# A change to a kernel

A Trainium2 kernel in raw Bass. Each change is traced through the code before it is run; then its result is given, and at the end why.

## The inputs

From the reference program:

~~~python
kernel_name = 'mk_decoder_postln_d1_seqx_r4_02fa18'
~~~

The reference program's inputs, by name, type and shape:

~~~text
x: float32 [32, 256, 256]
ctx_1024: float32 [32, 77, 256]
L0_attn_qkv_w: float32 [48, 256]
L0_attn_qkv_b: float32 [48]
L0_attn_proj_w: float32 [256, 256]
L0_attn_proj_b: float32 [256]
L0_ffn_bn_gamma: float32 [256]
L0_ffn_bn_beta: float32 [256]
L0_ffn_w_q: float32 [2048, 256]
L0_ffn_keys_p: float32 [8, 64, 2, 128]
L0_ffn_down: float32 [16384, 256]
L0_ffn_up: float32 [16384, 256]
~~~

## The kernel

This version passes the check below. Parts that the changes do not touch are left out, as marked.

~~~python
from contextlib import ExitStack
import concourse.bass as bass
from concourse import mybir
F32 = mybir.dt.float32
I32 = mybir.dt.int32
U32 = mybir.dt.uint32
ALU = mybir.AluOpType
ACT = mybir.ActivationFunctionType
AX = mybir.AxisListType
P = 128
BIG = 1e30
TINY = 1e-30
EPS = 1e-5
def decoder_layer(nc, x, xT, ctx_rows_d, ctx_cols_d, wqkvT_d, bqkv_d, projT_d, projb_d, gamma_d, beta_d, wq_d,
                  keysT_d, table_d, out_d):
    NB, S2, C = ctx_rows_d.shape
    T = x.shape[0] // NB
    NT = T // P
    CC = C // P
    HS = wqkvT_d.shape[1] // 3
    NHEAD = C // HS
    TILES = x.shape[0] // P
    KD, NPH, NK = keysT_d.shape
    NH = NPH // 2
    K = 8
    NE, W2 = table_d.shape
    NG = 4
    RG = (S2 + NG - 1) // NG
    RP = NG * RG
    W = T + 1
    SLOTS = 4
    assert NB == P // NG and C == T == 2 * P and W2 == 2 * C and NK == 64 and KD == P and NH == 2 * SLOTS
    ctx = ExitStack()
    with ctx:
        def sb(name, shape, dt=F32):
            return ctx.enter_context(nc.sbuf_tensor(name, shape, dt))
        def sem(name):
            return ctx.enter_context(nc.semaphore(name))
        x1_d = nc.dram_tensor("x1_scratch", (x.shape[0], C), F32, kind="Internal").ap()
        x2_d = nc.dram_tensor("x2_scratch", (x.shape[0], C), F32, kind="Internal").ap()
        dist_d = nc.dram_tensor("dist_scratch", (NB, RP * T), F32, kind="Internal").ap()
        bank = [ctx.enter_context(nc.psum_tensor(f"bank{i}", [P, 512], F32)) for i in range(8)]
        ident = sb("ident", [P, P])
        iota_i = sb("iota_i", [P, T], I32)
        iota = sb("iota", [P, T])
        iota8 = sb("iota8", [P, K])
        causal = sb("causal", [P, NT, P])
        ones = sb("ones", [P, RP])
        fold = sb("fold", [P, NB])
        wqk = sb("wqk", [P, CC, 48])
        wv = sb("wv", [P, CC, HS])
        bias_qk = sb("bias_qk", [48, 1])
        bias_v = sb("bias_v", [P, HS])
        proj = sb("proj", [HS + 1, C])
        gamma = sb("gamma", [P, CC])
        beta = sb("beta", [P, CC])
        keymap = sb("keymap", [P, CC, NPH * NK])
        ctx_rows = sb("ctx_rows", [RP, NB, C])
        ctx_norm = sb("ctx_norm", [RP, NB])
        bn = sb("bn", [P, CC, NB, 6])
        bn_mv = sb("bn_mv", [P, CC, 2])
        bn_scale = sb("bn_scale", [P, CC])
        bn_shift = sb("bn_shift", [P, CC])
        bn_tmp = sb("bn_tmp", [P, CC])
        eps_col = sb("eps_col", [P, 1])
        w_in = sem("w_in")
        wq_in = sem("wq_in")
        ctx_in = sem("ctx_in")
        consts = sem("consts")
        setup_v = sem("setup_v")
        keymap_mm = sem("keymap_mm")
        keymap_done = sem("keymap_done")
        x_in = [sem(f"x_in{i}") for i in range(2)]
        p_in = sem("p_in")
        xT_in = [sem(f"xT_in{i}") for i in range(2)]
        qkv_mm = sem("qkv_mm")
        qk_ready = sem("qk_ready")
        v_ready = sem("v_ready")
        wei_mm = sem("wei_mm")
        weid_ready = sem("weid_ready")
        weio_ready = sem("weio_ready")
        head_mm = sem("head_mm")
        head_ready = sem("head_ready")
        attn_mm = sem("attn_mm")
        sum_done = sem("sum_done")
        var_ready = sem("var_ready")
# ... lines 87 to 96 left out
        dist_out = [sem(f"dist_out{i}") for i in range(2)]
        cost_in = [sem(f"cost_in{g}") for g in range(NG)]
        table_init = sem("table_init")
        path_init = sem("path_init")
# ... lines 101 to 137 left out
        def rest(eng, spare):
            eng.sem_inc(spare, 1)
        def later(b, n):
            return not (isinstance(b, int) and b < n)
        def pipeline(eng, stages, peel, total=NB):
            def step(i, par):
                for stage, lag in stages:
                    if lag is None:
                        stage()
                        continue
                    b = i - lag
                    if not isinstance(b, int) or 0 <= b < total:
                        stage(b, (par + lag) % 2)
            for i in range(peel):
                step(i, i % 2)
            with eng.Fori(peel // 2, total // 2) as j:
                for par in range(2):
                    step(2 * j + par, par)
            for i in range(total, total + max(lag or 0 for _, lag in stages)):
                step(i, i % 2)
        def dmas(b, par):
            return 8 * (b - par) + 16
        with ExitStack() as st:
            def sa(name, shape, dt=F32):
                return st.enter_context(nc.sbuf_tensor(name, shape, dt))
            projT = sa("projT", [HS, C * NHEAD])
            ctx_cols = sa("ctx_cols", [P, CC, NB, S2])
            ctxm2 = sa("ctxm2", [P, 2, CC, RP])
            x_sb = sa("x_sb", [P, 2, NT, C])
            xT_sb = sa("xT_sb", [P, 2, CC, T])
            qT = sa("qT", [HS, 2, T])
            kT = sa("kT", [HS, 2, T])
            v_sb = sa("v_sb", [P, 2, NT, HS])
            weiT = sa("weiT", [P, 2, 3, P])
            headT = sa("headT", [HS + 1, 2, T])
            y1 = sa("y1", [P, 2, NT, C])
            st1 = sa("st1", [P, 2, NT, 6])
# ... lines 175 to 182 left out
            sq_scr = sa("sq_scr", [RP, 8, C])
            ps_qk, ps_v = bank[0][0:48, 0:T], bank[6][:, 0:NT * HS].rearrange("p (t d) -> p t d", t=NT)
            ps_wei = bank[1][:, 0:3 * P].rearrange("p (k t) -> p k t", k=3)
            ps_head = bank[2][0:HS, 0:T]
            ps_attn = bank[3][:, :].rearrange("p (t c) -> p t c", t=NT)
            ps_x1T = bank[4][:, :].rearrange("p (c t) -> p c t", c=CC)
            ps_dist = bank[5][0:RP, 0:T]
            block = st.enter_context(nc.Block())
            xb = x.rearrange("(b t p) c -> b p t c", b=NB, t=NT)
            x1b = x1_d.rearrange("(b t p) c -> b p t c", b=NB, t=NT)
            xTb = xT.rearrange("(k p) (b t) -> b p k t", k=CC, b=NB)
            @block.sync
            def _(sp):
                def one(ap, b):
                    return ap[bass.ds(b, 1)].rearrange("a p t c -> (a p) t c")
                def load_xT(b, par):
                    if isinstance(b, int) and b == 1:
                        for dst, src in ((projT[:, :], projT_d), (proj[HS:HS + 1, :], projb_d),
                                         (gamma[:, :], gamma_d), (beta[:, :], beta_d)):
                            sp.dma_start(dst, src).then_inc(p_in, 16)
                    if isinstance(b, int) and b == 2:
                        sp.wait_ge(consts, 6)
                        sp.dma_start(ctx_rows[0:S2, :, :], ctx_rows_d.rearrange("b s c -> s b c"))\
                            .then_inc(ctx_in, 16)
                        sp.dma_start(ctx_cols[:, :, :, :], ctx_cols_d.rearrange("(k p) b s -> p k b s", k=CC))\
                            .then_inc(ctx_in, 16)
                    if later(b, 2):
                        sp.wait_ge(qkv_mm, b - 1)
                    sp.dma_start(xT_sb[:, par], one(xTb, b)).then_inc(xT_in[par], 16)
                def load_x(b, par):
                    if later(b, 2):
                        sp.wait_ge(sum_done, b - 1)
                    sp.dma_start(x_sb[:, par], one(xb, b)).then_inc(x_in[par], 16)
                def store_x1(b, par):
                    sp.wait_ge(x1_ready, b + 1)
                    sp.dma_start(one(x1b, b), x1_sb[:, par]).then_inc(x1_out[par], 16)
                def store_dist(b, par):
                    sp.wait_ge(root_ready, b + 1)
                    sp.dma_start(dist_d[bass.ds(b, 1)].rearrange("a (i j) -> (a i) j", i=RP),
                                 dist_sb[:, par]).then_inc(dist_out[par], 16)
                for dst, src in ((wqk[:, :, 0:HS], wqkvT_d[:, 0:HS].rearrange("(k p) d -> p k d", k=CC)),
                                 (wqk[:, :, 32:32 + HS], wqkvT_d[:, HS:2 * HS].rearrange("(k p) d -> p k d", k=CC)),
                                 (wv[:, :, :], wqkvT_d[:, 2 * HS:].rearrange("(k p) d -> p k d", k=CC)),
                                 (bias_qk[0:HS, :], bqkv_d[0:HS]), (bias_qk[32:32 + HS, :], bqkv_d[HS:2 * HS]),
                                 (bias_v[:, :], bqkv_d[2 * HS:].rearrange("d a -> a d").to_broadcast([P, HS]))):
                    sp.dma_start(dst, src).then_inc(w_in, 16)
                pipeline(sp, [(load_xT, 0), (load_x, 5), (store_x1, 7), (store_dist, 11)], 14)
                for par in range(2):
                    sp.wait_ge(x1_out[par], 16 * NB // 2)
                    sp.wait_ge(dist_out[par], 16 * NB // 2)
            @block.gpsimd
            def _(pool):
                pool.memset(wqk[:, :, HS:32], 0.0)
                pool.memset(ones[:, :], 1.0)
                pool.memset(headT[:, :, :], 1.0)
                pool.memset(ctxm2[:, :, :, :], 0.0)
                pool.memset(eps_col[:, :], EPS)
                pool.memset(ident[:, :], 0.0)
                pool.memset(causal[:, :, :], 1.0)
                pool.iota(iota_i[:, :], [[1, T]], base=0, channel_multiplier=0)
                pool.drain()
                pool.affine_select(out=ident[:, :], in_=ident[:, :], compare_op=ALU.not_equal, fill=1.0, base=0,
                                   pattern=[[-1, P]], channel_multiplier=1)
                pool.affine_select(out=causal[:, :, :], in_=causal[:, :, :], compare_op=ALU.is_ge, fill=0.0,
                                   base=0, pattern=[[0, NT], [1, P]], channel_multiplier=-1)
                pool.drain()
                pool.memset(ctx_rows[64:RP, :, :], 0.0)
                pool.drain()
                pool.nop().then_inc(consts, 6)
                def squares(b, par):
                    pool.wait_ge(x1T_ready, b + 1)
                    pool.tensor_tensor(x1sq[:, :, :], x1T[:, par], x1T[:, par], ALU.mult)
                    pool.drain()
                    if later(b, 2):
                        pool.wait_ge(dist_mm, b - 1)
                    pool.tensor_tensor(x1sum[:, par, :], x1sq[:, 0, :], x1sq[:, 1, :], ALU.add).then_inc(sq_ready, 1)
                    pool.drain()
                pipeline(pool, [(squares, 0)], 2)
            @block.tensor
            def _(pe):
                def qkv(b, par):
                    pe.wait_ge(xT_in[par], dmas(b, par))
                    if later(b, 1):
                        pe.wait_ge(qk_ready, b)
                        pe.wait_ge(v_ready, b)
                    for c in range(CC):
                        pe.matmul(ps_qk, wqk[:, c, :], xT_sb[:, par, c, :], start=(c == 0), stop=(c == CC - 1))
                    for t in range(NT):
                        for c in range(CC):
                            mm = pe.matmul(ps_v[:, t, :], xT_sb[:, par, c, t * P:(t + 1) * P], wv[:, c, :],
                                           start=(c == 0), stop=(c == CC - 1))
                    mm.then_inc(qkv_mm, 1)
                def wei(b, par):
                    pe.wait_ge(qk_ready, b + 1)
                    if later(b, 1):
                        pe.wait_ge(weio_ready, b)
                    pe.matmul(ps_wei[:, 0, :], kT[:, par, P:T], qT[:, par, P:T], start=True, stop=True)
                    pe.matmul(ps_wei[:, 1:3, :].rearrange("p k t -> p (k t)"), kT[:, par, 0:P], qT[:, par, :],
                              start=True, stop=True).then_inc(wei_mm, 1)
                def head(b, par):
                    pe.wait_ge(v_ready, b + 1)
                    pe.wait_ge(weid_ready, b + 1)
                    pe.wait_ge(weio_ready, b + 1)
                    if later(b, 1):
                        pe.wait_ge(head_ready, b)
                    pe.matmul(ps_head, v_sb[:, par, 0, :], weiT[:, par, 1:3, :].rearrange("p k t -> p (k t)"),
                              start=True, stop=False)
                    pe.matmul(ps_head[:, P:T], v_sb[:, par, 1, :], weiT[:, par, 0, :], start=False, stop=True)\
                        .then_inc(head_mm, 1)
                def attn(b, par):
                    pe.wait_ge(head_ready, b + 1)
                    if later(b, 1):
                        pe.wait_ge(sum_done, b)
                    for t in range(NT):
                        mm = pe.matmul(ps_attn[:, t, :], headT[:, par, t * P:(t + 1) * P], proj[:, :],
                                       start=True, stop=True)
                    mm.then_inc(attn_mm, 1)
                def turn_x1(b, par):
                    pe.wait_ge(x1_ready, b + 1)
                    if later(b, 1):
                        pe.wait_ge(x1T_ready, b)
                    for c in range(CC):
                        for t in range(NT):
                            mm = pe.transpose(ps_x1T[:, c, t * P:(t + 1) * P], x1_sb[:, par, t, c * P:(c + 1) * P],
                                              ident[:, :])
                    mm.then_inc(x1T_mm, 1)
                def dist(b, par):
                    pe.wait_ge(ctxm2_ready, b + 1)
                    pe.wait_ge(x1T_ready, b + 1)
                    if later(b, 1):
                        pe.wait_ge(dist_ready, b)
                    for c in range(CC):
                        pe.matmul(ps_dist, ctxm2[:, par, c, :], x1T[:, par, c, :], start=(c == 0), stop=False)
                    pe.wait_ge(sq_ready, b + 1)
                    pe.matmul(ps_dist, ones[:, :], x1sum[:, par, :], start=False, stop=True).then_inc(dist_mm, 1)
                pe.wait_ge(consts, 6)
                pe.wait_ge(w_in, 16 * 6)
                pe.wait_ge(setup_v, 1)
                pipeline(pe, [(qkv, 0), (wei, 1), (head, 2), (attn, 3), (turn_x1, 6), (dist, 7)], 10)
            @block.scalar
            def _(act):
                def qk(b, par):
                    act.wait_ge(qkv_mm, b + 1)
                    if later(b, 2):
                        act.wait_ge(wei_mm, b - 1)
                    act.activation(qT[:, par, :], ps_qk[0:HS, :], ACT.Identity, bias=bias_qk[0:HS, :])
                    act.activation(kT[:, par, :], ps_qk[32:32 + HS, :], ACT.Identity, bias=bias_qk[32:32 + HS, :])\
                        .then_inc(qk_ready, 1)
                def wei_off(b, par):
                    act.wait_ge(weid_ready, b + 1)
                    act.wait_ge(wei_mm, b + 1)
                    if later(b, 2):
                        act.wait_ge(head_mm, b - 1)
                    act.activation(weiT[:, par, 2, :], ps_wei[:, 2, :], ACT.Copy).then_inc(weio_ready, 1)
                def x1_cols(b, par):
                    act.wait_ge(x1T_mm, b + 1)
                    if later(b, 2):
                        act.wait_ge(dist_mm, b - 1)
                        act.wait_ge(sq_ready, b - 1)
                    act.activation(x1T[:, par], ps_x1T[:, :, :], ACT.Copy).then_inc(x1T_ready, 1)
                def ctx_scale(b, par):
                    if not later(b, 1):
                        act.wait_ge(ctx_in, 32)
                    if later(b, 2):
                        act.wait_ge(dist_mm, b - 1)
                    rest(act, act_rests)
                    act.activation(ctxm2[:, par, :, 0:S2],
                                   ctx_cols[:, :, bass.ds(b, 1), :].rearrange("p k a s -> p k (a s)"),
                                   ACT.Copy, scale=-2.0).then_inc(ctxm2_ready, 1)
                def head(b, par):
                    act.wait_ge(head_mm, b + 1)
                    if later(b, 2):
                        act.wait_ge(attn_mm, b - 1)
                    act.activation(headT[0:HS, par, :], ps_head, ACT.Copy).then_inc(head_ready, 1)
                def std(b, par):
                    act.wait_ge(var_ready, b + 1)
                    act.activation(sd1[:, par, :], mv1[:, par, :, 1], ACT.Sqrt, bias=eps_col[:, :])\
                        .then_inc(std_ready, 1)
                def root(b, par):
                    act.wait_ge(dist_ready, b + 1)
                    act.activation(dist_sb[:, par, :], dist_sb[:, par, :], ACT.Sqrt).then_inc(root_ready, 1)
                act.wait_ge(consts, 6)
                act.wait_ge(w_in, 96)
                pipeline(act, [(qk, 0), (head, 2), (std, 4), (wei_off, 1), (ctx_scale, 6), (x1_cols, 6), (root, 9)], 12)
            @block.vector
            def _(dve):
                def v(b, par):
                    dve.wait_ge(qkv_mm, b + 1)
                    if later(b, 2):
                        dve.wait_ge(head_mm, b - 1)
                    dve.tensor_tensor(v_sb[:, par], ps_v, bias_v[:, None, :].to_broadcast([P, NT, HS]), ALU.add)\
                        .then_inc(v_ready, 1)
                def wei_diag(b, par):
                    dve.wait_ge(wei_mm, b + 1)
                    if later(b, 2):
                        dve.wait_ge(head_mm, b - 1)
                    dve.tensor_tensor(weiT[:, par, 0:2, :], ps_wei[:, 0:2, :], causal[:, :, :], ALU.mult)\
                        .then_inc(weid_ready, 1)
                def dist(b, par):
                    dve.wait_ge(dist_mm, b + 1)
                    if later(b, 2):
                        dve.wait_ge(dist_out[par], dmas(b, par) - 16)
                    dve.tensor_scalar(dist_sb[:, par, :], ps_dist, ctx_norm[:, bass.ds(b, 1)], TINY, ALU.add, ALU.max)\
                        .then_inc(dist_ready, 1)
                def residual(b, par):
                    dve.wait_ge(attn_mm, b + 1)
                    dve.wait_ge(x_in[par], dmas(b, par))
                    dve.tensor_tensor(y1[:, par], ps_attn, x_sb[:, par], ALU.add).then_inc(sum_done, 1)
                def recip(b, par):
                    dve.wait_ge(std_ready, b + 1)
                    dve.reciprocal(rs1[:, par, :], sd1[:, par, :])
                def settle():
                    dve.drain()
                def stats(b, par):
                    for t in range(NT):
                        dve.bn_stats(out=st1[:, par, t, :], in_=y1[:, par, t, :])
                def aggr(b, par):
                    for t in range(NT):
                        last = dve.bn_aggr(out=mv1[:, par, t, :], in_=st1[:, par, t, :])
                    last.then_inc(var_ready, 1)
                def scale(b, par):
                    if later(b, 2):
                        dve.wait_ge(x1_out[par], dmas(b, par) - 16)
                        dve.wait_ge(x1T_mm, b - 1)
                    for t in range(NT):
                        last = dve.tensor_scalar(x1_sb[:, par, t, :], y1[:, par, t, :], mv1[:, par, t, 0:1],
                                                 rs1[:, par, t:t + 1], ALU.subtract, ALU.mult)
                    last.then_inc(x1_ready, 1)
                def norms(b, par):
                    if not later(b, 1):
                        dve.wait_ge(ctx_in, 32)
                    if isinstance(b, int) and b < NB // 8:
                        for k in range(8 * b, 8 * b + 8):
                            dve.tensor_tensor_reduce(out=sq_scr[:, k % 8, :], in0=ctx_rows[:, k, :],
                                                     in1=ctx_rows[:, k, :], scale=1.0, scalar=0.0, op0=ALU.mult,
                                                     op1=ALU.add, accum_out=ctx_norm[:, k:k + 1])
                dve.wait_ge(consts, 6)
                dve.wait_ge(w_in, 96)
                dve.wait_ge(p_in, 64)
                dve.tensor_copy(iota[:, :], iota_i[:, :])
                dve.tensor_copy(iota8[:, :], iota_i[:, 0:K])
                dve.tensor_reduce(fold[:, :], ident[:, :].rearrange("p (g b) -> p b g", g=NG), AX.X, ALU.add)
                dve.tensor_reduce(proj[0:HS, :], projT[:, :].rearrange("d (c h) -> d c h", h=NHEAD), AX.X, ALU.add)\
                    .then_inc(setup_v, 1)
                pipeline(dve, [(residual, 4), (recip, 5), (dist, 8), (v, 0), (wei_diag, 1), (settle, None), (norms, 2),
                               (stats, 4), (scale, 5), (settle, None), (aggr, 4)], 10)
        with ExitStack() as st:
            def sw(name, shape, dt=F32):
                return st.enter_context(nc.sbuf_tensor(name, shape, dt))
            cost = sw("cost", [P, RG * T])
            acc = sw("acc", [P, (RG + 1) * W])
            best = sw("best", [P, RG * T])
            is_left = sw("is_left", [P, RG * T])
            entry = sw("entry", [P, RG * T])
            picked = sw("picked", [P, 2, T])
            path = sw("path", [P, RG + 1])
            lo_hi = sw("lo_hi", [P, 2, RP])
            bounds = sw("bounds", [RP, 2, NB])
            wq_rows = sw("wq_rows", [P, NPH, C])
            keysT = sw("keysT", [P, NPH, NK])
            above = sw("above", [S2, 2, T])
            mask = sw("mask", [S2, 2, T])
            x1_sb = sw("x1_again", [P, 2, NT, C])
            y2 = sw("y2", [P, 2, NT, C])
# ... lines 447 to 451 left out
            x2_sb = sw("x2_sb", [P, 2, NT, C])
            ps_bounds = bank[0][0:RP, 0:2 * NB].rearrange("p (a b) -> p a b", a=2)
            ps_warp = [bank[1 + i][:, :].rearrange("p (t c) -> p t c", t=NT) for i in range(2)]
            ps_x2T = [bank[3 + i][:, :].rearrange("p (c t) -> p c t", c=CC) for i in range(2)]
            ps_key = [bank[4 + i] for i in range(4)]
            x1b = x1_d.rearrange("(b t p) c -> b p t c", b=NB, t=NT)
            x2b = x2_d.rearrange("(b t p) c -> b p t c", b=NB, t=NT)
            acc3 = acc[:, :].rearrange("p (r w) -> p r w", w=W)
            block = st.enter_context(nc.Block())
            @block.sync
            def _(sp):
                for g in range(NG):
                    sp.dma_start(cost[NB * g:NB * (g + 1), :], dist_d[:, RG * T * g:RG * T * (g + 1)])\
                        .then_inc(cost_in[g], 16)
                sp.dma_start(keysT[:, :, :], keysT_d).then_inc(wq_in, 16)
                sp.dma_start(wq_rows[:, :, :], wq_d.rearrange("(g d) c -> d g c", g=NPH)).then_inc(wq_in, 16)
                def one(ap, b):
                    return ap[bass.ds(b, 1)].rearrange("a p t c -> (a p) t c")
                def load(b, par):
                    if later(b, 2):
                        sp.wait_ge(sum2_done, b - 1)
                    sp.dma_start(x1_sb[:, par], one(x1b, b)).then_inc(x1_in[par], 16)
                def store(b, par):
                    sp.wait_ge(x2_ready, b + 1)
                    sp.dma_start(one(x2b, b), x2_sb[:, par]).then_inc(x2_out[par], 16)
                pipeline(sp, [(load, 0), (store, 5)], 6)
                for par in range(2):
                    sp.wait_ge(x2_out[par], 16 * NB // 2)
            @block.gpsimd
            def _(pool):
                pool.memset(acc[:, :], BIG)
                pool.drain()
                pool.memset(acc[0:NB, 0:1], 0.0)
                pool.memset(best[:, :], BIG)
                pool.memset(lo_hi[:, :, :], 0.0)
                pool.memset(path[:, :], 0.0)
                pool.drain()
                pool.nop().then_inc(table_init, 1)
            @block.scalar
            def _(act):
                act.wait_ge(keymap_mm, 1)
                for i in range(4):
                    kc = act.activation(keymap[:, i // 2, (i % 2) * 512:(i % 2 + 1) * 512], ps_key[i][:, :], ACT.Copy)
                kc.then_inc(keymap_done, 1)
                act.wait_ge(bounds_mm, 1)
                act.activation(bounds[:, :, :], ps_bounds, ACT.Copy).then_inc(bounds_ready, 1)
                def std(b, par):
                    act.wait_ge(var2_ready, b + 1)
                    act.activation(sd2[:, par, :], mv2[:, par, :, 1], ACT.Sqrt, bias=eps_col[:, :])\
                        .then_inc(std2_ready, 1)
                def norm(b, par):
                    act.wait_ge(shift2_ready, b + 1)
                    if later(b, 2):
                        act.wait_ge(x2_out[par], dmas(b, par) - 16)
                        act.wait_ge(x2T_mm, b - 1)
                    for t in range(NT):
                        last = act.activation(x2_sb[:, par, t, :], y2[:, par, t, :], ACT.Identity,
                                              scale=rs2[:, par, t:t + 1], bias=nb2[:, par, t:t + 1])
                    last.then_inc(x2_ready, 1)
                pipeline(act, [(norm, 3), (std, 2)], 6)
                act.wait_ge(bnvar_ready, 1)
                act.activation(bn_tmp[:, :], bn_mv[:, :, 1], ACT.Sqrt, bias=eps_col[:, :]).then_inc(bnstd_ready, 1)
            @block.tensor
            def _(pe):
                pe.wait_ge(wq_in, 32)
                for c in range(CC):
                    for g in range(NPH):
                        mm = pe.matmul(ps_key[2 * c + g // NH][:, (g % NH) * NK:(g % NH + 1) * NK],
                                       wq_rows[:, g, c * P:(c + 1) * P], keysT[:, g, :], start=True, stop=True)
                mm.then_inc(keymap_mm, 1)
                pe.wait_ge(path_done, 1)
                for a in range(2):
                    mm = pe.matmul(ps_bounds[:, a, :], lo_hi[:, a, :], fold[:, :], start=True, stop=True)
                mm.then_inc(bounds_mm, 1)
                def warp(b, par):
                    pe.wait_ge(mask_ready, b + 1)
                    if later(b, 2):
                        pe.wait_ge(sum2_done, b - 1)
                    for t in range(NT):
                        mm = pe.matmul(ps_warp[par][:, t, :], mask[:, par, t * P:(t + 1) * P],
                                       ctx_rows[0:S2, bass.ds(b, 1), :].rearrange("s a c -> s (a c)"),
                                       start=True, stop=True)
                    mm.then_inc(warp_mm, 1)
                def turn(b, par):
                    pe.wait_ge(x2_ready, b + 1)
                    if later(b, 2):
                        pe.wait_ge(bn_done, b - 1)
                    for c in range(CC):
                        for t in range(NT):
                            mm = pe.transpose(ps_x2T[par][:, c, t * P:(t + 1) * P],
                                              x2_sb[:, par, t, c * P:(c + 1) * P], ident[:, :])
                    mm.then_inc(x2T_mm, 1)
                pe.wait_ge(keymap_done, 1)
                pipeline(pe, [(turn, 4), (warp, 1)], 6)
            @block.vector
            def _(dve):
                dve.wait_ge(table_init, 1)
                for g in range(NG):
                    q = slice(NB * g, NB * (g + 1))
                    rows = min(RG, S2 - RG * g)
                    dve.wait_ge(cost_in[g], 16)
                    if g:
                        dve.tensor_copy(acc[q, 0:W], acc[NB * (g - 1):NB * g, RG * W:(RG + 1) * W])
                        dve.drain()
                    def row(r):
                        dve.tensor_tensor(best[q, bass.ds(r * T, T)], acc[q, bass.ds(r * W + 1, T)],
                                          acc[q, bass.ds(r * W, T)], ALU.min)
                        dve.drain()
                        dve.tensor_tensor_scan(acc[q, bass.ds(r * W + W + 1, T)], best[q, bass.ds(r * T, T)],
                                               cost[q, bass.ds(r * T, T)], BIG, ALU.min, ALU.add)
                        dve.drain()
                    U = 10
# ... lines 564 to 575 left out
                dve.scalar_tensor_tensor(out=best3, in0=entry3, scalar=-0.75,
                                         in1=iota[:, None, :].to_broadcast([P, RG, T]), op0=ALU.mult, op1=ALU.add)
                dve.drain()
                dve.scalar_tensor_tensor(out=best[:, :], in0=is_left[:, :], scalar=-1.0, in1=best[:, :],
                                         op0=ALU.add, op1=ALU.mult)
                dve.drain()
                dve.tensor_tensor_scan(entry[:, :], is_left[:, :], best[:, :], 0.0, ALU.mult, ALU.subtract)
# ... lines 583 to 585 left out
                def climb(q, r, par):
                    dve.scalar_tensor_tensor(out=picked[q, par, :], in0=iota[q, :], scalar=path[q, bass.ds(r + 1, 1)],
                                             in1=best[q, bass.ds(r * T, T)], op0=ALU.is_le, op1=ALU.mult,
                                             accum_out=path[q, bass.ds(r, 1)])
                    dve.drain()
                for g in range(NG - 1, -1, -1):
                    q, rows = slice(NB * g, NB * (g + 1)), min(RG, S2 - RG * g)
                    if g == NG - 1:
                        dve.memset(path[q, rows:rows + 1], float(T - 1))
                    else:
                        dve.tensor_copy(path[q, RG:RG + 1], path[NB * (g + 1):NB * (g + 2), 0:1])
                    dve.drain()
                    U = 10
# ... lines 599 to 602 left out
                    for r in range(rows - 1 - (rows // U * U if rows // U > 1 else 0), -1, -1):
                        climb(q, r, r % 2)
                for g in range(NG):
                    q, rows = slice(NB * g, NB * (g + 1)), min(RG, S2 - RG * g)
                    for a in range(2):
                        dve.tensor_copy(lo_hi[q, a, RG * g:RG * g + rows], path[q, a:a + rows])
# ... lines 609 to 611 left out
                def masks_above(b, par):
                    dve.tensor_scalar(above[:, par, :], iota[0:S2, :], bounds[0:S2, 0, bass.ds(b, 1)], None, ALU.is_ge)
                def masks(b, par):
                    if later(b, 2):
                        dve.wait_ge(warp_mm, b - 1)
                    dve.scalar_tensor_tensor(out=mask[:, par, :], in0=iota[0:S2, :],
                                             scalar=bounds[0:S2, 1, bass.ds(b, 1)], in1=above[:, par, :],
                                             op0=ALU.is_le, op1=ALU.mult).then_inc(mask_ready, 1)
                def add(b, par):
                    dve.wait_ge(warp_mm, b + 1)
                    dve.wait_ge(x1_in[par], dmas(b, par))
                    if later(b, 2):
                        dve.wait_ge(x2_ready, b - 1)
                    dve.tensor_tensor(y2[:, par], ps_warp[par], x1_sb[:, par], ALU.add).then_inc(sum2_done, 1)
                def stats(b, par):
                    for t in range(NT):
                        dve.bn_stats(out=st2[:, par, t, :], in_=y2[:, par, t, :])
                def aggr(b, par):
                    for t in range(NT):
                        last = dve.bn_aggr(out=mv2[:, par, t, :], in_=st2[:, par, t, :])
                    last.then_inc(var2_ready, 1)
                def recip(b, par):
                    dve.wait_ge(std2_ready, b + 1)
                    dve.reciprocal(rs2[:, par, :], sd2[:, par, :])
                def shift(b, par):
                    dve.scalar_tensor_tensor(out=nb2[:, par, :], in0=mv2[:, par, :, 0], scalar=-1.0,
                                             in1=rs2[:, par, :], op0=ALU.mult, op1=ALU.mult)\
                        .then_inc(shift2_ready, 1)
                def chan_stats(b, par):
                    dve.wait_ge(x2T_mm, b + 1)
                    for c in range(CC):
                        last = dve.bn_stats(out=bn[:, c, bass.ds(b, 1), :].rearrange("p a s -> p (a s)"),
                                            in_=ps_x2T[par][:, c, :])
                    last.then_inc(bn_done, 1)
                def settle():
                    dve.drain()
                pipeline(dve, [(masks_above, 0), (add, 2), (recip, 3), (settle, None), (masks, 0), (shift, 3), (chan_stats, 5),
                               (stats, 2), (settle, None), (aggr, 2)], 8)
                dve.drain()
                for c in range(CC):
# ... lines 652 to 661 left out
        with ExitStack() as st:
            def se(name, shape, dt=F32):
                return st.enter_context(nc.sbuf_tensor(name, shape, dt))
            HK = NH * K
# ... lines 666 to 694 left out
            ROUTE_AT = 3
            def tiles(eng, step):
                for n in range(2):
                    step(n, n)
                with eng.Fori(1, TILES // 2 - 1) as j:
                    for par in range(2):
                        step(2 * j + par, par)
                for n in range(TILES - 2, TILES):
                    step(n, n % 2)
            block = st.enter_context(nc.Block())
            @block.sync
            def _(sp):
                def load(n, par):
                    if not (isinstance(n, int) and n < 2):
                        sp.wait_ge(sum3_done, n - 1)
                        sp.wait_ge(xT_mm, n - 1)
                        sp.wait_ge(x2c_ready, n - 1)
                    sp.dma_start(x2_sb[:, par], x2t[bass.ds(n, 1)].rearrange("a p c -> (a p) c"))\
                        .then_inc(x2_in[par], 16)
                def store(n, par):
                    sp.wait_ge(y_ready, n + 1)
                    sp.dma_start(outt[bass.ds(n, 1)].rearrange("a p c -> (a p) c"), yo[:, par])\
                        .then_inc(y_out[par], 16)
                load(0, 0)
                def step(n, par):
                    if not (isinstance(n, int) and n < 1):
                        pass
                    if not (isinstance(n, int) and n == TILES - 1):
                        load(n + 1, 1 - par)
                    if not (isinstance(n, int) and n < 1):
                        store(n - 1, 1 - par)
                tiles(sp, step)
                store(TILES - 1, 1)
                for par in range(2):
                    sp.wait_ge(y_out[par], 16 * TILES // 2)
            @block.gpsimd
            def _(pool):
                def step(n, par):
                    pool.wait_ge(idx_ready, n + 1)
                    for h in range(NH):
                        if not (isinstance(n, int) and n * NH + h < SLOTS):
                            pool.wait_ge(chunk_done, n * NH + (h + 1 - SLOTS))
                        rest(pool, pool_rests)
                        for k in range(K):
                            e = h * K + k
                            pool.indirect_dma_start(
                                out=rows[:, h % SLOTS, k, :], out_offset=None, in_=table_d,
                                in_offset=bass.IndirectOffsetOnAxis(ap=idx[:, par, e:e + 1], axis=0),
                            ).then_inc(gathered[h % SLOTS], 16)
                tiles(pool, step)
            @block.tensor
            def _(pe):
                def route(n, par):
                    pe.wait_ge(x2_in[par], 8 * (n - par) + 16)
                    if not (isinstance(n, int) and n < 1):
                        pe.wait_ge(xn_ready, n)
                    for c in range(CC):
                        mm = pe.transpose(ps_xT[:, c, :], x2_sb[:, par, c * P:(c + 1) * P], ident[:, :])
                    mm.then_inc(xT_mm, 1)
                    pe.wait_ge(xn_ready, n + 1)
                    if not (isinstance(n, int) and n < 1):
                        pe.wait_ge(scores_read, n)
                    for s in range(2):
                        for c in range(CC):
                            mm = pe.matmul(ps_score[s][:, :], xnT[:, c, :], keymap[:, c, s * 512:(s + 1) * 512],
                                           start=(c == 0), stop=(c == CC - 1))
                    mm.then_inc(score_mm, 1)
                def step(n, par):
                    for h in range(NH):
                        if h == 1 and not (isinstance(n, int) and n == TILES - 1):
                            route(n + 1, 1 - par)
                        pe.wait_ge(diag_ready, n * NH + (h + 1))
                        if h == 0 and not (isinstance(n, int) and n < 2):
                            pe.wait_ge(sum3_done, n - 1)
                        for k in range(K):
                            mm = pe.matmul(ps_out[par], diag[:, h % 2, k, :], rows[:, h % SLOTS, k, C:W2],
                                           start=(h == 0 and k == 0), stop=(h == NH - 1 and k == K - 1))
                        mm.then_inc(chunk_done, 1)
                route(0, 0)
                tiles(pe, step)
            @block.scalar
            def _(act):
                def route(n, par):
                    act.wait_ge(x2_in[par], 8 * (n - par) + 16)
                    if not (isinstance(n, int) and n < 2):
                        act.wait_ge(hid_ready, NH * (n - 1))
                    act.activation(ps_x2[par], x2_sb[:, par], ACT.Copy).then_inc(x2c_ready, 1)
                    act.wait_ge(xT_mm, n + 1)
                    if not (isinstance(n, int) and n < 1):
                        act.wait_ge(score_mm, n)
                    for c in range(CC):
                        last = act.activation(xnT[:, c, :], ps_xT[:, c, :], ACT.Identity, scale=bn_scale[:, c:c + 1],
                                              bias=bn_shift[:, c:c + 1])
                    last.then_inc(xn_ready, 1)
                def gates(n, par):
                    act.wait_ge(idx_ready, n + 1)
                    if not (isinstance(n, int) and n < 2):
                        act.wait_ge(coef_ready, NH * (n - 1))
                    act.activation(gate[:, par, :], sel[:, :, :].rearrange("p h k -> p (h k)"), ACT.Sigmoid)\
                        .then_inc(gate_ready, 1)
                def gelu(n, par, h):
                    act.wait_ge(hid_ready, n * NH + (h + 1))
                    act.activation(gel[:, par, h * K:(h + 1) * K], hid[:, par, h * K:(h + 1) * K], ACT.Gelu)\
                        .then_inc(gelu_ready, 1)
                def diags(n, par, h):
                    act.wait_ge(coef_ready, n * NH + (h + 1))
                    if not (isinstance(n, int) and n * NH + h < 2):
                        act.wait_ge(chunk_done, n * NH + (h - 1))
                    for k in range(K):
                        last = act.activation(diag[:, h % 2, k, :], ident[:, :], ACT.Copy,
                                              scale=coef[:, par, h * K + k:h * K + k + 1])
                    last.then_inc(diag_ready, 1)
                def std(n, par):
                    act.wait_ge(var3_ready, n + 1)
                    act.activation(sd3[:, :], mv3[:, 1:2], ACT.Sqrt, bias=eps_col[:, :]).then_inc(std3_ready, 1)
                act.wait_ge(norm_ready, 1)
                route(0, 0)
                gates(0, 0)
                def step(n, par):
                    more = not (isinstance(n, int) and n == TILES - 1)
                    for h in range(NH):
                        gelu(n, par, h)
                        diags(n, par, h)
                        if h == 1:
                            if not (isinstance(n, int) and n < 1):
                                std(n - 1, 1 - par)
                            if more:
                                route(n + 1, 1 - par)
                        if h == ROUTE_AT and more:
                            gates(n + 1, 1 - par)
                tiles(act, step)
                std(TILES - 1, 1)
            @block.vector
            def _(dve):
                def route(n, par):
# ... lines 830 to 833 left out
                    def score(p, h):
                        return ps_score[p][:, h * NK:(h + 1) * NK]
# ... lines 836 to 868 left out
                    dve.scalar_tensor_tensor(out=idx[:, par, :], in0=half_key[:, 0, :], scalar=float(NK),
                                             in1=half_key[:, 1, :], op0=ALU.mult, op1=ALU.add).then_inc(idx_ready, 1)
                def hidden(n, par, h):
                    dve.wait_ge(gathered[h % SLOTS], n * (2 * 16 * K) + 16 * K * (h // SLOTS + 1))
                    for k in range(K):
                        last = dve.tensor_tensor_reduce(
                            out=rows[:, h % SLOTS, k, 0:C], in0=rows[:, h % SLOTS, k, 0:C], in1=ps_x2[par], scale=1.0, scalar=0.0,
                            op0=ALU.mult, op1=ALU.add, accum_out=hid[:, par, h * K + k:h * K + k + 1])
                    last.then_inc(hid_ready, 1)
                def coefs(n, par, h):
                    dve.wait_ge(gelu_ready, n * NH + (h + 1))
                    s = slice(h * K, (h + 1) * K)
                    dve.tensor_tensor(coef[:, par, s], gel[:, par, s], gate[:, par, s], ALU.mult)\
                        .then_inc(coef_ready, 1)
                def norm(n, par):
                    dve.wait_ge(chunk_done, NH * (n + 1))
                    dve.tensor_tensor(y3[:, :], ps_out[par], x2_sb[:, par], ALU.add).then_inc(sum3_done, 1)
                    dve.drain()
                    dve.bn_stats(out=st3[:, :], in_=y3[:, :])
                    dve.drain()
                    dve.bn_aggr(out=mv3[:, :], in_=st3[:, :]).then_inc(var3_ready, 1)
                def scale(n, par):
                    dve.wait_ge(std3_ready, n + 1)
                    dve.reciprocal(rs3[:, :], sd3[:, :])
                    dve.drain()
                    if not (isinstance(n, int) and n < 2):
                        dve.wait_ge(y_out[par], 8 * (n - par))
                    dve.tensor_scalar(yo[:, par, :], y3[:, :], mv3[:, 0:1], rs3[:, :], ALU.subtract, ALU.mult)\
                        .then_inc(y_ready, 1)
# ... lines 898 to 915 left out
def kernel(x, ctx_1024, L0_attn_qkv_w, L0_attn_qkv_b, L0_attn_proj_w, L0_attn_proj_b, L0_ffn_bn_gamma,
# ... lines 917 to 921 left out
    B, T, C = x.shape
# ... lines 923 to 944 left out
    for name, v in ins.items():
        arrays[f"in_{name}"] = v
        args.append(nc.dram_tensor(f"in_{name}", v.shape, mybir.dt.from_np(v.dtype), kind="ExternalInput").ap())
    args.append(nc.dram_tensor("out_y", (B * T, C), mybir.dt.float32, kind="ExternalOutput").ap())
# ... lines 949 to 952 left out
~~~

## The check

Each version is built for the chip and then run in the instruction-level simulator with its race detector on. The run must end, and the outputs must be finite and agree with the reference within bounds. A version can fail by a data race, a semaphore race, a deadlock, NaN or inf, wrong values, a read of memory that it has not written, or a refusal by the build. The simulator fills memory that was never written with NaN and refuses most reads of bytes that still belong to an earlier tile.

## Change 1, to the kernel above

~~~diff
--- before.py
+++ after.py
@@ -65,7 +65,7 @@
         eps_col = sb("eps_col", [P, 1])
         w_in = sem("w_in")
         wq_in = sem("wq_in")
-        ctx_in = sem("ctx_in")
+        ctx_in = [sem(f"ctx_in{i}") for i in range(NB // 8)]
         consts = sem("consts")
         setup_v = sem("setup_v")
         keymap_mm = sem("keymap_mm")
@@ -200,12 +200,15 @@
                         for dst, src in ((projT[:, :], projT_d), (proj[HS:HS + 1, :], projb_d),
                                          (gamma[:, :], gamma_d), (beta[:, :], beta_d)):
                             sp.dma_start(dst, src).then_inc(p_in, 16)
-                    if isinstance(b, int) and b == 2:
-                        sp.wait_ge(consts, 6)
-                        sp.dma_start(ctx_rows[0:S2, :, :], ctx_rows_d.rearrange("b s c -> s b c"))\
-                            .then_inc(ctx_in, 16)
-                        sp.dma_start(ctx_cols[:, :, :, :], ctx_cols_d.rearrange("(k p) b s -> p k b s", k=CC))\
-                            .then_inc(ctx_in, 16)
+                    if isinstance(b, int) and 2 <= b < 2 + NB // 8:
+                        if b == 2:
+                            sp.wait_ge(consts, 6)
+                        some = slice(8 * (b - 2), 8 * (b - 1))
+                        sp.dma_start(ctx_rows[0:S2, some, :], ctx_rows_d[some].rearrange("b s c -> s b c"))\
+                            .then_inc(ctx_in[b - 2], 16)
+                        sp.dma_start(ctx_cols[:, :, some, :],
+                                     ctx_cols_d[:, some].rearrange("(k p) b s -> p k b s", k=CC))\
+                            .then_inc(ctx_in[b - 2], 16)
                     if later(b, 2):
                         sp.wait_ge(qkv_mm, b - 1)
                     sp.dma_start(xT_sb[:, par], one(xTb, b)).then_inc(xT_in[par], 16)
@@ -226,7 +229,7 @@
                                  (bias_qk[0:HS, :], bqkv_d[0:HS]), (bias_qk[32:32 + HS, :], bqkv_d[HS:2 * HS]),
                                  (bias_v[:, :], bqkv_d[2 * HS:].rearrange("d a -> a d").to_broadcast([P, HS]))):
                     sp.dma_start(dst, src).then_inc(w_in, 16)
-                pipeline(sp, [(load_xT, 0), (load_x, 5), (store_x1, 7), (store_dist, 11)], 14)
+                pipeline(sp, [(load_xT, 0), (load_x, 5), (store_x1, 7), (store_dist, 10)], 12)
                 for par in range(2):
                     sp.wait_ge(x1_out[par], 16 * NB // 2)
                     sp.wait_ge(dist_out[par], 16 * NB // 2)
@@ -291,6 +294,8 @@
                         .then_inc(head_mm, 1)
                 def attn(b, par):
                     pe.wait_ge(head_ready, b + 1)
+                    if not later(b, 1):
+                        pe.wait_ge(setup_v, 1)
                     if later(b, 1):
                         pe.wait_ge(sum_done, b)
                     for t in range(NT):
@@ -317,7 +322,6 @@
                     pe.matmul(ps_dist, ones[:, :], x1sum[:, par, :], start=False, stop=True).then_inc(dist_mm, 1)
                 pe.wait_ge(consts, 6)
                 pe.wait_ge(w_in, 16 * 6)
-                pe.wait_ge(setup_v, 1)
                 pipeline(pe, [(qkv, 0), (wei, 1), (head, 2), (attn, 3), (turn_x1, 6), (dist, 7)], 10)
             @block.scalar
             def _(act):
@@ -342,7 +346,8 @@
                     act.activation(x1T[:, par], ps_x1T[:, :, :], ACT.Copy).then_inc(x1T_ready, 1)
                 def ctx_scale(b, par):
                     if not later(b, 1):
-                        act.wait_ge(ctx_in, 32)
+                        for part in ctx_in:
+                            act.wait_ge(part, 32)
                     if later(b, 2):
                         act.wait_ge(dist_mm, b - 1)
                     rest(act, act_rests)
@@ -363,7 +368,7 @@
                     act.activation(dist_sb[:, par, :], dist_sb[:, par, :], ACT.Sqrt).then_inc(root_ready, 1)
                 act.wait_ge(consts, 6)
                 act.wait_ge(w_in, 96)
-                pipeline(act, [(qk, 0), (head, 2), (std, 4), (wei_off, 1), (ctx_scale, 6), (x1_cols, 6), (root, 9)], 12)
+                pipeline(act, [(root, 9), (qk, 0), (head, 2), (std, 4), (wei_off, 1), (ctx_scale, 6), (x1_cols, 6)], 12)
             @block.vector
             def _(dve):
                 def v(b, par):
@@ -409,23 +414,24 @@
                                                  rs1[:, par, t:t + 1], ALU.subtract, ALU.mult)
                     last.then_inc(x1_ready, 1)
                 def norms(b, par):
-                    if not later(b, 1):
-                        dve.wait_ge(ctx_in, 32)
                     if isinstance(b, int) and b < NB // 8:
+                        dve.wait_ge(ctx_in[b], 32)
                         for k in range(8 * b, 8 * b + 8):
                             dve.tensor_tensor_reduce(out=sq_scr[:, k % 8, :], in0=ctx_rows[:, k, :],
                                                      in1=ctx_rows[:, k, :], scale=1.0, scalar=0.0, op0=ALU.mult,
                                                      op1=ALU.add, accum_out=ctx_norm[:, k:k + 1])
+                def setup(b, par):
+                    if not later(b, 1):
+                        dve.wait_ge(p_in, 64)
+                        dve.tensor_reduce(proj[0:HS, :], projT[:, :].rearrange("d (c h) -> d c h", h=NHEAD), AX.X,
+                                          ALU.add).then_inc(setup_v, 1)
+                        dve.tensor_copy(iota[:, :], iota_i[:, :])
+                        dve.tensor_copy(iota8[:, :], iota_i[:, 0:K])
+                        dve.tensor_reduce(fold[:, :], ident[:, :].rearrange("p (g b) -> p b g", g=NG), AX.X, ALU.add)
                 dve.wait_ge(consts, 6)
                 dve.wait_ge(w_in, 96)
-                dve.wait_ge(p_in, 64)
-                dve.tensor_copy(iota[:, :], iota_i[:, :])
-                dve.tensor_copy(iota8[:, :], iota_i[:, 0:K])
-                dve.tensor_reduce(fold[:, :], ident[:, :].rearrange("p (g b) -> p b g", g=NG), AX.X, ALU.add)
-                dve.tensor_reduce(proj[0:HS, :], projT[:, :].rearrange("d (c h) -> d c h", h=NHEAD), AX.X, ALU.add)\
-                    .then_inc(setup_v, 1)
-                pipeline(dve, [(residual, 4), (recip, 5), (dist, 8), (v, 0), (wei_diag, 1), (settle, None), (norms, 2),
-                               (stats, 4), (scale, 5), (settle, None), (aggr, 4)], 10)
+                pipeline(dve, [(residual, 4), (recip, 5), (v, 0), (wei_diag, 1), (setup, 1), (settle, None), (norms, 4),
+                               (stats, 4), (dist, 8), (scale, 5), (settle, None), (aggr, 4)], 10)
         with ExitStack() as st:
             def sw(name, shape, dt=F32):
                 return st.enter_context(nc.sbuf_tensor(name, shape, dt))
@@ -474,7 +480,7 @@
                 def store(b, par):
                     sp.wait_ge(x2_ready, b + 1)
                     sp.dma_start(one(x2b, b), x2_sb[:, par]).then_inc(x2_out[par], 16)
-                pipeline(sp, [(load, 0), (store, 5)], 6)
+                pipeline(sp, [(load, 0), (store, 3)], 6)
                 for par in range(2):
                     sp.wait_ge(x2_out[par], 16 * NB // 2)
             @block.gpsimd
~~~

### Trace

1. The diff, in order.
 - `ctx_in`: one semaphore becomes a list of NB // 8. NB = P // NG = 32, so four.
 - `load_xT`: the two whole context DMAs at b = 2 become four pairs at b = 2..5, each covering eight batches of `ctx_rows` and `ctx_cols`.
 - First SP pipeline: `store_dist` lag 11 to 10, peel 14 to 12.
 - PE: the `setup_v` wait moves from the head of the stream into `attn(0)`.
 - ACT: `ctx_scale(0)` waits for all four semaphores. `root` moves to the front of each step.
 - DVE: `norms` waits per part and goes from lag 2 to 4. `dist` moves behind the first `settle`. The setup work becomes a stage at lag 1.
 - Second phase SP: `store` lag 5 to 3.

2. Context slices. For b = 2, 3, 4, 5, `slice(8 * (b - 2), 8 * (b - 1))` gives 0:8, 8:16, 16:24, 24:32, so all 32 batches are covered. Indices `ctx_in[b - 2]` are 0..3. The peel is 12, so all four b are Python ints. `ctx_rows_d[some]` is (8, S2, C) turned to s b c, against [S2, 8, C]. `ctx_cols_d[:, some]` is (C, 8, S2) turned to p k b s, against [P, CC, 8, S2]. Shapes agree. The last dimension is contiguous on both sides and partitions come from dim 0.

3. Does skipping `wait_ge(consts, 6)` at b = 3..5 expose the Pool memset of `ctx_rows[64:RP]`? SP's sequencer has already passed that wait at b = 2, and later DMAs are issued after it. Consts is incremented only after a drain. Ordered.

4. Semaphore arithmetic. Each `ctx_in[i]` gets two DMAs of 16, and every wait is for 32, the total. The Trainium skill on DMA says that only the full count shows that data has landed, and that partial counts from two DMAs sharing a semaphore mislead. Here no wait asks for less than both, so the sharing is harmless.

5. `norms`. At lag 4 it runs b = 0..3 at steps 4..7, all inside peel 10. In the loop b is not an int, and the epilogue has b ≥ 4, so nothing repeats. Part b is issued at SP step b + 2. `norms(b)` reads only columns 8b..8b+7, which `dve.wait_ge(ctx_in[b], 32)` guards, while other DMAs fill other columns. `sq_scr` uses k % 8: eight distinct slots per call, with `settle` between calls.

6. Is `ctx_norm` complete before `dist`? The first `dist(0)` is at DVE step 8, and the last `norms(3)` at step 7. Drains stand at step 7's second `settle` and step 8's first. That covers the same-engine read-after-write, which the Trainium skill on VectorE says its implicit DRAIN does not make safe. Columns 0..31 are all written by then.

7. ACT's `ctx_scale(0)` at step 6 needs the part issued at SP step 5. That DMA is issued before `load_xT(5)` waits for `qkv_mm` ≥ 4. SP step 4 waits for ≥ 3, met by `qkv(2)`. Neither needs ACT step 6, so there is no cycle. Later `ctx_scale` calls follow on the same sequencer.

8. Setup. `setup(0)` runs at DVE step 1; for other b, `not later(b, 1)` is false. It waits for p_in 64, from four DMAs issued at SP step 1 before any later wait. The reduce writes `proj[0:HS]` and raises `setup_v`. The first reader of `proj` is `attn(0)` at PE step 3, now preceded by `pe.wait_ge(setup_v, 1)`. Row HS came by DMA, and DVE waited for it before the reduce, so PE is ordered behind it too. Do earlier PE stages need the removed wait? `qkv` reads `wqk`, `wv`, `xT_sb`; `wei` reads qT and kT; `head` reads `v_sb` and `weiT`. Each has consts, w_in or its own ready semaphore. `iota`, `iota8` and `fold` have no printed reader in this block; the readers are in later blocks, after DVE has completed this one.

9. SP step i now holds `load_xT(i)`, `load_x(i-5)`, `store_x1(i-7)`, `store_dist(i-10)`. Take i = 12, the first loop step: `store_dist(2)` waits for `root(2)`, first at ACT step 11. That needs `dist(2)` at DVE step 10, preceded by `residual(6)`, `recip(5)`, `v(10)`, `wei_diag(9)`. Their loads are `x(6)` at SP step 11 and `xT(10)` at SP step 10, both issued. The last step is 31 + 10 = 41, storing b = 31; the final waits for 256 per parity see sixteen stores each. The parity (par + 10) % 2 equals that of b.

10. Does `root` at the front hold up `qk`? ACT step 20 begins with `root(11)`, needing `dist(11)` at DVE step 19. Before it stand `residual(15)`, `recip(14)`, `v(19)`, `wei_diag(18)`, `stats(15)`. `attn(15)` is PE step 18. `x(15)` is SP step 20, preceded by `store_dist(9)` at SP step 19, whose `root(9)` is ACT step 18. `std(14)` is ACT step 18. `v(19)` needs `qkv(19)`, which needs `qk(18)` from ACT step 18, and `head(17)` at PE step 19. `wei(18)` needs `wei_off(17)`, ACT step 18. PE `dist(11)` is PE step 18 and needs `x1_cols(11)`, ACT step 17. Nothing needs ACT step 20.

11. DVE `dist` now comes after `v` and `wei_diag`. PE step 19 ends with `dist(12)`, waiting for `dist_ready` 12, that is `dist(11)` in DVE step 19. The preceding `v(19)` and `wei_diag(18)` need PE `qkv(19)`, `head(17)` and `wei(18)`, all ahead of `dist(12)` in PE step 19. `attn(16)` there needs `residual(15)`, first in DVE step 19. `turn_x1(13)` needs `scale(13)` from DVE step 18. DVE `dist(11)` also waits for the store of b = 9 at SP step 19, shown reachable above. No loop closes.

12. Reuse of `dist_sb`: `dist(b)` still waits `dmas(b, par) - 16`, so the slot's previous store has landed. For b = 2 that is 16, one store. Counts cannot mix two stores because `store_dist(b)` follows `dist(b)` through `root_ready`. ps_dist is rewritten only after `dist_ready`. The `recip`, first drain, `scale` chain and the `stats`, second drain, `aggr` chain keep their drains.

13. Second phase. `store(b)` at SP step b + 3 waits for `norm(b)`, ACT step b + 3, which needs `shift(b)` at DVE step b + 3. Before it, `add(b+1)` needs x1 loaded at SP step b + 1, and `masks(b+3)` needs `warp(b+1)`, PE step b + 2. `turn(b-2)`, wanted by `norm(b)`, is PE step b + 2 and needs `chan_stats(b-4)`, DVE step b + 1. No load beyond b + 3 is needed. The last store is at 31 + 3 = 34, with 256 per parity. Peel 6 exceeds the lag, and parity follows b.

14. Three semaphores are added, and no buffer grows. The riskiest new access is `dist` reading `ctx_norm` filled by later `norms`; step 7's `settle` before `dist(0)` at step 8 closes it. The riskiest wait, ACT's leading `root`, resolves in DVE's previous step. The forecast is a pass, with residual risk in the hand-checked cross-engine order.

Verdict before the run: it passes the check (chance of passing: 91 in 100).

### Result

The version passed the check.

## Why change 1 passed

A near version failed with a semaphore race:

~~~text
SemaphoreRace: DVE (I-1144) waits for semaphore $102 ctx_in >= 32, which can be met by SP (I-65) (incremented it to 16), SP (I-66) (incremented it to 32) and also by SP (I-77) (incremented it to 112), SP (I-78) (incremented it to 128): on hardware the wait may pass after either.
~~~

From that version to this one (the hunks that bear on the fault; 2 others are left out):

~~~diff
--- before.py
+++ after.py
@@ -66,5 +66,5 @@
         w_in = sem("w_in")
         wq_in = sem("wq_in")
-        ctx_in = sem("ctx_in")
+        ctx_in = [sem(f"ctx_in{i}") for i in range(NB // 8)]
         consts = sem("consts")
         setup_v = sem("setup_v")
@@ -206,7 +206,8 @@
                         some = slice(8 * (b - 2), 8 * (b - 1))
                         sp.dma_start(ctx_rows[0:S2, some, :], ctx_rows_d[some].rearrange("b s c -> s b c"))\
-                            .then_inc(ctx_in, 16)
+                            .then_inc(ctx_in[b - 2], 16)
                         sp.dma_start(ctx_cols[:, :, some, :],
-                                     ctx_cols_d[:, some].rearrange("(k p) b s -> p k b s", k=CC)).then_inc(ctx_in, 16)
+                                     ctx_cols_d[:, some].rearrange("(k p) b s -> p k b s", k=CC))\
+                            .then_inc(ctx_in[b - 2], 16)
                     if later(b, 2):
                         sp.wait_ge(qkv_mm, b - 1)
@@ -345,5 +347,6 @@
                 def ctx_scale(b, par):
                     if not later(b, 1):
-                        act.wait_ge(ctx_in, 4 * NB)
+                        for part in ctx_in:
+                            act.wait_ge(part, 32)
                     if later(b, 2):
                         act.wait_ge(dist_mm, b - 1)
@@ -413,18 +416,20 @@
                 def norms(b, par):
                     if isinstance(b, int) and b < NB // 8:
-                        dve.wait_ge(ctx_in, 32 * (b + 1))
+                        dve.wait_ge(ctx_in[b], 32)
                         for k in range(8 * b, 8 * b + 8):
                             dve.tensor_tensor_reduce(out=sq_scr[:, k % 8, :], in0=ctx_rows[:, k, :],
                                                      in1=ctx_rows[:, k, :], scale=1.0, scalar=0.0, op0=ALU.mult,
                                                      op1=ALU.add, accum_out=ctx_norm[:, k:k + 1])
+                def setup(b, par):
+                    if not later(b, 1):
+                        dve.wait_ge(p_in, 64)
+                        dve.tensor_reduce(proj[0:HS, :], projT[:, :].rearrange("d (c h) -> d c h", h=NHEAD), AX.X,
+                                          ALU.add).then_inc(setup_v, 1)
+                        dve.tensor_copy(iota[:, :], iota_i[:, :])
+                        dve.tensor_copy(iota8[:, :], iota_i[:, 0:K])
+                        dve.tensor_reduce(fold[:, :], ident[:, :].rearrange("p (g b) -> p b g", g=NG), AX.X, ALU.add)
                 dve.wait_ge(consts, 6)
                 dve.wait_ge(w_in, 96)
-                dve.wait_ge(p_in, 64)
-                dve.tensor_copy(iota[:, :], iota_i[:, :])
-                dve.tensor_copy(iota8[:, :], iota_i[:, 0:K])
-                dve.tensor_reduce(fold[:, :], ident[:, :].rearrange("p (g b) -> p b g", g=NG), AX.X, ALU.add)
-                dve.tensor_reduce(proj[0:HS, :], projT[:, :].rearrange("d (c h) -> d c h", h=NHEAD), AX.X, ALU.add)\
-                    .then_inc(setup_v, 1)
-                pipeline(dve, [(residual, 4), (recip, 5), (v, 0), (wei_diag, 1), (settle, None), (norms, 4),
+                pipeline(dve, [(residual, 4), (recip, 5), (v, 0), (wei_diag, 1), (setup, 1), (settle, None), (norms, 4),
                                (stats, 4), (dist, 8), (scale, 5), (settle, None), (aggr, 4)], 10)
         with ExitStack() as st:
~~~

The riskiest place is `norms(b)`, which reads `ctx_rows[:, k, :]` for k = 8b..8b+7 while DMAs for other parts may still be in flight. `dve.wait_ge(ctx_in[b], 32)` keeps it right. Only the two DMAs of part b raise `ctx_in[b]`, each by 16, so 32 is that semaphore's full total.

The near version sent all eight DMAs to one `ctx_in` and waited for `32 * (b + 1)`. The message shows the wait for 32 could be met by I-65 and I-66, raising it to 16 and 32, but also by I-77 and I-78, raising it to 112 and 128. Those are likely the first and last pairs; the message does not name their lines. The near version's ACT wait for `4 * NB` = 128 asked for the full total and was not ambiguous.

The deciding rule is in the message and in the Trainium skill on DMA: completion is not FIFO per issuing engine, and increments of a later DMA can fill a lower count. One semaphore per part removes that. Each per-part wait needs both DMAs, so their order does not matter. `ctx_scale(0)` waits for all four parts, and later calls carry no context wait of their own.

The trace in hindsight. The forecast was right. Steps 4 and 5 decided it: two increments of 16 per `ctx_in[i]`, every wait at 32, and each `norms(b)` guarded by its own part. The trace did not spell out that one shared counter with rising thresholds would have failed; the near run shows it. The pass settles, for the simulator, the doubts over the leading `root`, the shorter store lags and the moved `setup_v` wait in steps 8 to 13. Behaviour on the chip was not run. One statement rested on left-out lines: step 8 places the readers of `iota8` in later blocks, and no printed line reads it.

To carry over. When one DMA load is split into parts consumed separately, check that no wait for an early part counts on a semaphore that DMAs of later parts also raise, unless their increments are ordered after the wait or after the increments that it counts. A wait for the full total of everything that raises it is sound.
